# A change to a kernel

A Trainium2 kernel in raw Bass. Each change is traced through the code before it is run; then its result is given, and at the end why.

## The inputs

From the reference program:

~~~python
kernel_name = 'mk_adj_preln_d2_adj_r2_a79ab7'
~~~

The reference program's inputs, by name, type and shape:

~~~text
x: float32 [16, 512, 128]
adj: float32 [512, 512]
L0_gnn_alpha_train: float32 [512]
L0_gnn_w: float32 [128, 128]
L0_gnn_d: float32 [128]
L0_gnn_fc_in_w: float32 [128, 128]
L0_gnn_fc_in_b: float32 [128]
L1_gnn_W: float32 [128, 384]
~~~

## The kernel

This version passes the check below. Parts that the changes do not touch are left out, as marked.

~~~python
import math
from collections import namedtuple
from contextlib import ExitStack
import concourse.bass as bass
# ... lines 5 to 11 stand in the diff
HEADS = 4
HD = D // HEADS
T = N // 128
GB = 4
NG = B // GB
STEPS = 8
DT = 1.0 / STEPS
ROWS = 68
EPS = 1e-5
NEG = -1e30
SCALE = float(HD) ** -0.5
CREDIT = 1
WARM_START = 20
LOOP_BATCHES = 2
def wait(eng, sem, value):
    if isinstance(value, int) and value <= 0:
        return
    eng.wait_ge(sem, value)
def nothing(*_):
    pass
Steps = namedtuple("Steps", "u v z y back tail", defaults=[nothing] * 6)
Programs = namedtuple("Programs", "sync gpsimd scalar vector tensor")
def settle(eng, waits_met):
    eng.sem_inc(waits_met, 1)
def twin(nc, ctx, name, shape):
# ... lines 37 to 46 left out
def split3(eng, psum, pairs, first=True, last=True):
    mm = None
    for n, ((lh, ll), (rh, rl)) in enumerate(pairs):
        eng.matmul(psum, lh, rh, start=(first and n == 0), stop=False)
        eng.matmul(psum, lh, rl, start=False, stop=False)
        mm = eng.matmul(psum, ll, rh, start=False, stop=(last and n == len(pairs) - 1))
# ... lines 53 to 61 left out
def norm_stats(dve, nm, n, src, tiles):
    for t in tiles:
# ... lines 64 to 80 left out
def norm_scale(dve, nm, src, dst, tiles):
    for t in tiles:
        ins = dve.tensor_scalar(dst(t), src(t), nm.mv[:, t, 0:1], nm.std[:, t:t + 1], ALU.subtract, ALU.mult)
# ... lines 84 to 98 left out
def first_norm_load(eng, ln, x, g, b):
    wait(eng, ln.norm.norm_done, GB * g + b - 1)
    eng.dma_start(ln.x_ln[b % 2][:, :, :],
                  batch_of(x, GB * g + b).rearrange("o (p t) d -> p (o t) d", t=T)).then_inc(ln.xl_in[b % 2], 16)
def first_norm_dve(dve, ln, g, b, part):
# ... lines 104 to 109 left out
    elif part == 1:
        norm_var(dve, ln.norm, n)
    elif part == 2:
# ... lines 113 to 118 left out
def first_norm_act(act, ln, g, b):
# ... lines 120 to 124 left out
    act.activation(ln.u0_h[:, b, :, :], ln.u0[:, b, :, :], ACT.Copy).then_inc(ln.u0h_done, 1)
# ... lines 126 to 131 left out
def setup_stage(nc, ctx, sem, x, adj, alpha, w, d, fcw, fcb, wqkv, keep, ln):
    def sb(name, shape, dt=F32):
        return ctx.enter_context(nc.sbuf_tensor(name, shape, dt))
    a_nat = sb("a_nat", [128, T, N])
# ... lines 136 to 144 left out
    p_nat = sb("p_nat", [128, T, N])
    p_h = sb("p_h", [128, T, N], F32R)
    p_l = sb("p_l", [128, T, N], F32R)
# ... lines 148 to 155 left out
    src = sb("src", [128, 3, 3, D])
# ... lines 157 to 159 left out
    s_rows = sb("s_rows", [ROWS, N], F32R)
# ... lines 161 to 200 left out
    def gpsimd(pool):
# ... lines 202 to 229 left out
        for r, at in enumerate((0, 1, 2, 2)):
            cols = f_pad[:, at, r:r + 65:32]
            pool.tensor_scalar(cols, cols, f_b[:, 0:1], None, ALU.add).then_inc(pad_done, 1)
# ... lines 233 to 237 left out
        for k in range(STEPS, -1, -1):
            if STEPS - k in (1, 2, 3, 5):
                pool.wait_ge(q_done, (1, 2, 3, 5).index(STEPS - k) + 1)
# ... lines 241 to 249 left out
    def scalar(act):
# ... lines 251 to 257 left out
        def high_row(t):
            act.wait_ge(p_done, t + 1)
            act.activation(p_h[:, t, :], p_nat[:, t, :], ACT.Copy).then_inc(ph_done, 1)
        def q_copy(n):
            bank, lo, hi = Q_BANKS[n]
            act.wait_ge(q_mm, n + 1)
            act.activation(q_pow[:, lo:hi, :].rearrange("p j e -> p (j e)"), bank, ACT.Copy).then_inc(q_done, 1)
        high_row(0)
        act.wait_ge(wt_mm, 1)
        act.activation(w_t[:, :], ps_w[:, 0:D], ACT.Copy).then_inc(wt_done, 1)
        high_row(1)
        act.wait_ge(d_done, 2)
        act.activation(w_td[:, :], ps_w[:, 0:D], ACT.Copy, scale=d_dt[:, 0:1]).then_inc(wt_done, 1)
# ... lines 271 to 273 left out
        def high_power(k, m):
            act.wait_ge(pow_mm, k * T + m + 1)
            act.activation(keep["pH"][k][:, m, :], bank_p(k, m)[:, :], ACT.Copy).then_inc(pow_h, 1)
# ... lines 277 to 279 left out
        for t in range(T):
            junk = q_bin[:, :, :, :].rearrange("p r i e -> p (r i e)")[:, N * (t % 2):N * (t % 2 + 1)]
            wait(act, sum_done, t - 1)
            act.activation(junk, p_nat[:, t, :], ACT.Copy, accum_out=s_one[:, t:t + 1]).then_inc(sum_done, 1)
        act.wait_ge(sum_done, T)
        act.wait_ge(pick_done, 4)
        for c in pick:
            act.activation(spread(c, 2), three_times(s_one[:, :]), ACT.Copy).then_inc(col_high, 1)
        q_copy(2)
        act.wait_ge(ln.eps_done, 1)
        for n, (k, m) in enumerate(GROUPS):
# ... lines 291 to 295 left out
            elif n // 2 < GB - 1:
                first_norm_act(act, ln, 0, n // 2)
            if n == BIN_AT:
                act.wait_ge(c_mm, 1)
                act.activation(c_rows[:, :], ps_p[0][0:ROWS, 0:3 * D], ACT.Copy).then_inc(c_high, 1)
            if n == SRC_AT:
                act.wait_ge(q_in, 16)
                act.activation(keep["wH"][:, :], w_qkv[:, :], ACT.Copy).then_inc(qw_h, 1)
            if n == SRC_AT + 1:
                for j in range(3):
                    act.wait_ge(r_add, j + 1)
                    act.activation(keep["rH"][:, j, :], src[:, j, :, :].rearrange("p i e -> p (i e)"),
                                   ACT.Copy).then_inc(r_h, 1)
    def scalar_g(act):
        for t in range(T):
            act.wait_ge(g_mm, t + 1)
            act.activation(keep["g"][:, t, :], bank_g(t), ACT.Copy).then_inc(g_done, 1)
    def vector(dve):
# ... lines 314 to 320 left out
        col(dve.tensor_scalar(e_col[:, :], e_col[:, :], 1.0, None, ALU.add))
        col(dve.reciprocal(s_col[:, :], e_col[:, :]))
        col(dve.tensor_scalar(s_col[:, :], s_col[:, :], 0.5 * DT, None, ALU.mult))
        col(dve.tensor_scalar(c_col[:, :], s_col[:, :], -1.0, 1.0 - DT, ALU.mult, ALU.add))
        dve.wait_ge(ident_done, 2)
        def rows(t):
            dve.wait_ge(adj_in[t], 16)
            dst = p_nat[:, t, :].rearrange("p (u q) -> p u q", u=T)
            nat = a_nat[:, t, :].rearrange("p (q u) -> p u q", u=T)
            col(dve.tensor_scalar(dst, nat, s_col[:, t:t + 1], None, ALU.mult))
            diag = p_nat[:, t, t * 128:(t + 1) * 128]
            dve.scalar_tensor_tensor(out=diag, in0=ident[:, :], scalar=c_col[:, t:t + 1], in1=diag,
                                     op0=ALU.mult, op1=ALU.add).then_inc(p_done, 1)
        for t in range(T):
            rows(t)
# ... lines 336 to 341 left out
        def source(j):
# ... lines 343 to 345 left out
            else:
                dve.wait_ge(src_add, 1 + sum(STEPS - i for i in range(1, j)))
            if j in (1, 2, 3, 5):
                dve.wait_ge(q_done, (1, 2, 3, 5).index(j) + 1)
            for k in range(STEPS - j):
                at = src[:, k % 3, k // 3, :]
                dve.scalar_tensor_tensor(out=at, in0=q_pow[:, j, :], scalar=DT * math.comb(k + j, k),
                                         in1=dt_i[:, :] if j == 1 else at, op0=ALU.mult, op1=ALU.add).then_inc(src_add, 1)
# ... lines 354 to 359 left out
        for n, (k, m) in enumerate(GROUPS):
            low(k, m)
            if n == ROWS_AT + 1:
                dve.wait_ge(rs_mm, 1)
                dve.wait_ge(const_done, 6)
                dve.tensor_scalar(s_rows[:, :], ps_w[0:ROWS, :], one[0:ROWS, 0:1], None, ALU.add).then_inc(s_high, 1)
                dve.wait_ge(s_high, 1)
                dve.scalar_tensor_tensor(out=s_rows[32:36, :], in0=ps_w[32:36, :], scalar=one[32:36, 0:1],
                                         in1=s_rows[32:36, :].bitcast(F32), op0=ALU.add,
# ... lines 369 to 378 left out
            if n == SRC_AT:
                dve.wait_ge(src_add, 1 + sum(range(1, STEPS)))
                for j in range(3):
                    dve.wait_ge(r_mm, j + 1)
                    at = src[:, j, :, :].rearrange("p i e -> p (i e)")
                    dve.tensor_tensor(at, ps_c[:, j, 0:3 * D], at, ALU.add).then_inc(r_add, 1)
# ... lines 385 to 387 left out
    def tensor(pe):
# ... lines 389 to 392 left out
        def rows(t):
# ... lines 394 to 402 left out
        rows(0)
        keep_warm(pe, ps_c[:, 2, :], ident, 3)
        rows(1)
        keep_warm(pe, ps_c[:, 2, :], ident, 3)
        rows(2)
        pe.wait_ge(wt_done, 2)
        pe.matmul(Q_BANKS[0][0], w_td[:, :], w_t[:, :], start=True, stop=True).then_inc(q_mm, 1)
        rows(3)
        q_power(1, 1, 1, 2)
        keep_warm(pe, ps_c[:, 2, :], ident, 4)
        def power(k, m):
            if (k, m) != (1, 0):
                pe.wait_ge(pow_l, (k - 1) * T + m + 1)
            rows = slice(m * 128, (m + 1) * 128)
            high, low = keep["pH"][k - 1], keep["pL"][k - 1]
            bank = bank_p(k, m)
            def part(left, right, ready, first=False, last=False):
                for c in range(T):
                    ready(c)
                    mm = pe.matmul(bank[:, :], left[:, c, rows], right[:, c, :],
# ... lines 423 to 439 left out
        def row_sums():
# ... lines 441 to 443 left out
            for part, name in enumerate(("pH", "pL")):
# ... lines 445 to 460 left out
        for n, (k, m) in enumerate(GROUPS):
# ... lines 462 to 484 left out
def ode_stage(nc, ctx, sem, x, adj, x1_dram, qk_dram, v_dram, keep, ln):
    def sb(name, shape, dt=F32):
        return ctx.enter_context(nc.sbuf_tensor(name, shape, dt))
# ... lines 488 to 492 left out
    ht_h = [sb(f"ht_h{i}", [128, N], F32R) for i in range(2)]
    ht_l = [sb(f"ht_l{i}", [128, N], F32R) for i in range(2)]
    qk = [sb(f"qk{i}", [128, 2, N], F32R) for i in range(2)]
    vt, vt_raw = zip(*(twin(nc, ctx, f"vt{i}", [128, N]) for i in range(2)))
    v_nat = sb("v_nat", [128, N])
# ... lines 498 to 500 left out
    ut = sb("ut", [128, 2 * 2 * 3, N], F32R)
    ut_h, ut_l = ([ut[:, 6 * i + 3 * part:6 * i + 3 * part + 3, :] for i in range(2)] for part in range(2))
    v, v_raw = twin(nc, ctx, "v", [128, 3, T, GB, D])
    assert T * GB * D == 4 * N
# ... lines 505 to 528 left out
        sem(n) for n in ("ln2_st", "ln2_var", "ln2_std", "ln2_rs", "ln2_sh"))
# ... lines 530 to 541 left out
    def qk_parts(kind, pair, c):
# ... lines 543 to 545 left out
        return [part[:, 2 + which, :, :].rearrange("p b d -> p (b d)") for part in ((z_h, z_l), (v2_h, v2_l))[pair]]
    SPLIT = [i for i, (kind, _) in enumerate(BACK) if kind in "tqk"]
    VT = [i for i, (kind, _) in enumerate(BACK) if kind == "vt"]
    VN = [i for i, (kind, _) in enumerate(BACK) if kind == "v"]
    def freed(i, pair):
        if i in SPLIT:
            return kl_done, len(SPLIT) * pair + SPLIT.index(i) + 1
        if i in VT:
            return vt_done, len(VT) * pair + VT.index(i) + 1
        return vn_done, len(VN) * pair + VN.index(i) + 1
# ... lines 556 to 568 left out
    def tail_made(item):
        if item in SEQ:
            return k_mm, NB * (PR + 1) - 2 + SEQ.index(item) + 1
        return k_mm, NB * PR + item + 1
    def tail_high(item):
        return kh_done, len(SPLIT) * PR + 2 + HALVES.index(item) + 1
    def tail_low(item):
        return kl_done, len(SPLIT) * PR + 2 + HALVES.index(item) + 1
    def tail_freed(item):
# ... lines 578 to 581 left out
        if item in VN:
            return vn_done, len(VN) * PR + VN.index(item) + 1
        kind, c = item
        return (vt_done, len(VT) * PR + 1 + c + 1) if kind == "vt" else (tv_done, c + 1)
    def tail_bank(item):
        if item in SEQ:
            return SEQ_BANKS[SEQ.index(item) % len(SEQ_BANKS)]
        return HT_BANKS[item[1]] if item in HALVES and item not in EARLY else REST_BANKS[REST.index(item) % len(REST_BANKS)]
# ... lines 590 to 595 left out
    def tail_out_of(item):
# ... lines 597 to 604 left out
        row = 2 * ("q", "k").index(kind)
        return [tail_slab(c)[:, row + part, :] for part in range(2)]
    keep["bank_free"] = [tail_freed(i) for i in (("t", 2), ("k", 3), ("v", 2), ("t", 3), ("vt", 2), ("q", 3), ("vt", 3), ("v", 3))]
    keep["stored"] = [*((s, CREDIT + 16 * 2 * LAST) for s in qk_out), *((s, CREDIT + 32 * 2 * LAST) for s in qk1_out),
                      (v_out, CREDIT + 16 * GB * LAST)]
    keep["saved"] = [*keep["stored"], (x1_out, 16 * GB * LAST), (v_mm, T * B)]
    def group(g, steps, prev=True, following=True):
        def back(pair, lo, hi):
            if prev:
                steps.back(g - 1, pair, lo, hi)
# ... lines 615 to 619 left out
        back(0, 0, 2)
        steps.v(g, GB - 1, following)
        back(0, 2, 8)
        for t in range(T):
            steps.z(g, t)
            if t < 2:
                back(0, 8 + t, 9 + t)
            if t == 2:
                back(1, 0, 2)
        if not last:
            back(1, 2, 8)
        for t in range(T):
            steps.y(g, t)
            if t < 2 and not last:
                back(1, 8 + t, 9 + t)
    def run(eng, steps):
        group(0, steps, prev=False)
        with eng.Fori(1, NG - 1) as g:
# ... lines 638 to 642 left out
    def sync(sp):
# ... lines 644 to 657 left out
        def y_step(g, t):
            if not last_group(g):
                return
            if t == 0:
                wait(sp, ln.u_mm, 3 * B)
                wait(sp, ln.u0l_done, B)
                sp.dma_start(ln.u0[:, :, :, :].rearrange("p b t d -> p b (t d)"),
                             adj.rearrange("(p t) m -> p t m", t=T)).then_inc(keep["adj_in"], 16)
                for s, done in zip((*qk_out, *qk1_out), (16, 16, 32, 32)):
                    wait(sp, s, CREDIT + done * 2 * (LAST - 1))
# ... lines 668 to 671 left out
        def tail():
            def store_qk(b, row, src, done):
                rows = src.shape[1]
                sp.dma_start(batch_of(qk_dram, b)[:, :, row:row + rows, :].rearrange("o p s n -> p (o s) n"),
                             src.bitcast(F32)).then_inc(done, 16)
# ... lines 677 to 680 left out
            for item in [*EARLY, *SEQ]:
                if item in REST:
                    kind, c = BACK[item]
                    b = GB * LAST - 2 + c
                    if kind in ("q", "k"):
# ... lines 686 to 689 left out
                        else:
                            for part, src in enumerate((v2_h, v2_l)):
# ... lines 692 to 700 left out
                if kind in ("q", "k"):
                    row = 2 * ("q", "k").index(kind)
# ... lines 703 to 707 left out
        def back(g, pair, lo, hi):
            for i, (kind, c) in list(enumerate(BACK))[lo:hi]:
                b = 2 * pair + c
                if kind in ("q", "k"):
                    which = 0 if kind == "q" else 1
                    wait(sp, kl_done, len(SPLIT) * (2 * g + pair) + SPLIT.index(i) + 1)
                    if c == 0:
                        dst = batch_of(qk_dram, GB * g + b)[:, :, 2 * which:2 * which + 2, :].rearrange("o p s n -> p (o s) n")
                        sp.dma_start(dst, qk[which][:, :, :].bitcast(F32)).then_inc(qk_out[which], 16)
                    else:
                        for part, src in enumerate(qk_parts(kind, pair, c)):
                            row = 2 * which + part
                            dst = batch_of(qk_dram, GB * g + b)[:, :, row:row + 1, :].rearrange("o p s n -> p (o s n)")
                            sp.dma_start(dst, src.bitcast(F32)).then_inc(qk1_out[which], 16)
                if kind == "v":
                    wait(sp, vn_done, 2 * (2 * g + pair) + c + 1)
                    sp.dma_start(batch_of(v_dram, GB * g + b).rearrange("o p n -> p (o n)"), v_nat[:, :]).then_inc(v_out, 16)
        for s in (*qk_out, *qk1_out, v_out):
            sp.sem_inc(s, CREDIT)
        run(sp, Steps(u=u_step, v=v_step, y=y_step, back=back, tail=tail))
    def gpsimd(pool):
        def v_step(g, b, following):
# ... lines 730 to 736 left out
            pool.tensor_tensor(v[:, 0, :, b, :], v[:, 0, :, b, :], x_res[:, :, :], ALU.add).then_inc(xv_done, 1)
# ... lines 738 to 744 left out
        def tail():
            wait(pool, keep["adj_in"], 16)
            wait(pool, ln.u_mm, 3 * B)
# ... lines 748 to 752 left out
    def scalar(act):
        def u_step(g, b, prev):
            for k in range(3):
# ... lines 756 to 758 left out
                act.activation(ut_h[b % 2][:, k, :], u_bank(b, k)[:, :], ACT.Copy).then_inc(uh_done, 1)
# ... lines 760 to 784 left out
        def tail():
            def high(item):
# ... lines 787 to 791 left out
                elif item[0] == "t":
# ... lines 793 to 798 left out
                act.activation(tail_out_of(item)[0], tail_bank(item)[:, :], ACT.Copy).then_inc(kh_done, 1)
            def rest_vt(i):
# ... lines 801 to 803 left out
                act.activation(vt[c][:, :], tail_bank(i)[:, :], ACT.Copy).then_inc(vt_done, 1)
            def tail_vt(c):
                wait(act, *tail_made(("vt", c)))
                wait(act, *tail_made(LATE[c] if c < 2 else ("v", c - 2)))
                act.activation(vt[c % 2][:, :], tail_bank(("vt", c))[:, :], ACT.Copy).then_inc(vt_done, 1)
            def rest_v(i):
                wait(act, *tail_made(i))
                if BACK[i][1] == 0:
                    wait(act, v_out, CREDIT + 16 * 2 * PR)
                    act.activation(v_nat[:, :], tail_bank(i)[:, :], ACT.Copy).then_inc(vn_done, 1)
                else:
                    wait(act, xv_done, B)
                    act.activation(x_res[:, :, :].rearrange("p t d -> p (t d)"), tail_bank(i)[:, :], ACT.Copy).then_inc(vn_done, 1)
# ... lines 817 to 843 left out
        def v_step(g, b, following):
# ... lines 845 to 853 left out
            act.activation(v2_h[:, :, b, :], v[:, 2, :, b, :], ACT.Copy).then_inc(v2h_done, 1)
        def z_step(g, t):
# ... lines 856 to 861 left out
            act.activation(z_h[:, t, :, :], v[:, 1, t, :, :], ACT.Copy).then_inc(zh_done, 1)
        def back(g, pair, lo, hi):
            pr = 2 * g + pair
            for i, (kind, c) in list(enumerate(BACK))[lo:hi]:
                wait(act, k_mm, NB * pr + i + 1)
                src = BACK_BANKS[i % NK][:, :]
                if kind == "t":
                    if pair:
                        wait(act, k_mm, NB * (pr - 1) + VT[c] + 1)
                    act.activation(ht_h[c][:, :], src, ACT.Copy).then_inc(kh_done, 1)
                elif kind in ("q", "k"):
                    if c == 0:
                        wait(act, qk_out[0 if kind == "q" else 1], CREDIT + 16 * pr)
                    act.activation(qk_parts(kind, pair, c)[0], src, ACT.Copy).then_inc(kh_done, 1)
                elif kind == "vt":
                    if pair:
                        wait(act, k_mm, NB * (pr - 1) + VN[c] + 1)
                    act.activation(vt[c][:, :], src, ACT.Copy).then_inc(vt_done, 1)
                else:
                    wait(act, v_out, CREDIT + 16 * (2 * pr + c))
                    act.activation(v_nat[:, :], src, ACT.Copy).then_inc(vn_done, 1)
        run(act, Steps(u=u_step, v=v_step, back=back, z=z_step, y=y_step, tail=tail))
    def vector(dve):
# ... lines 885 to 912 left out
        def tail():
            def low(item):
                wait(dve, *tail_high(item))
                hi, dst = tail_out_of(item)
                if item not in EARLY and item[0] == "t" and item[1] < 2:
                    wait(dve, *tail_made(VT[item[1]]))
                dve.tensor_tensor(dst, tail_bank(item)[:, :], hi.bitcast(F32), ALU.subtract).then_inc(kl_done, 1)
# ... lines 920 to 948 left out
        def v_step(g, b, following):
            for t in range(T):
# ... lines 951 to 959 left out
                dve.tensor_tensor(v[:, :, t, b, :], ps_v[t % 2][:, 0:3 * D].rearrange("p (j d) -> p j d", j=3),
                                  keep["g"][:, t, :].rearrange("p (j d) -> p j d", j=3), ALU.add).then_inc(v_add, 1)
                if following:
                    first_norm_dve(dve, ln, g + 1, b, t)
        def z_step(g, t):
            wait(dve, z_mm, T * g + t + 1)
            wait(dve, v_add, T * GB * (g + 1))
            dve.tensor_tensor(v[:, 1, t, :, :], ps_z[t % 2][:, :].rearrange("p (b d) -> p b d", b=GB),
                              v[:, 1, t, :, :], ALU.add).then_inc(z_add, 1)
        def y_step(g, t):
            wait(dve, y_mm, T * g + t + 1)
            wait(dve, xv_done, GB * (g + 1))
            dve.tensor_tensor(v[:, 0, t, :, :], ps_z[t % 2][:, :].rearrange("p (b d) -> p b d", b=GB),
                              v[:, 0, t, :, :], ALU.add).then_inc(x1_add, 1)
# ... lines 974 to 976 left out
        def back(g, pair, lo, hi):
            pr = 2 * g + pair
            for i, (kind, c) in list(enumerate(BACK))[lo:hi]:
                if i not in SPLIT:
                    continue
                wait(dve, kh_done, len(SPLIT) * pr + SPLIT.index(i) + 1)
                src = BACK_BANKS[i % NK][:, :]
                if kind == "t":
                    if pair:
                        wait(dve, k_mm, NB * (pr - 1) + VT[c] + 1)
                    dst, high = ht_l[c][:, :], ht_h[c][:, :]
                else:
                    if c == 0:
                        wait(dve, qk_out[0 if kind == "q" else 1], CREDIT + 16 * pr)
                    high, dst = qk_parts(kind, pair, c)
                dve.tensor_tensor(dst, src, high.bitcast(F32), ALU.subtract).then_inc(kl_done, 1)
        run(dve, Steps(u=u_step, v=v_step, back=back, z=z_step, y=y_step, tail=tail))
    def tensor(pe):
# ... lines 995 to 1017 left out
        def v_step(g, b, following):
            nb = GB * g + b
            wait(pe, ul_done, 3 * nb + 3)
            if isinstance(g, int) and (g, b) == (0, 0):
                wait(pe, keep["powers"], 3 * T)
                for s, value in keep["weights"]:
                    wait(pe, s, value)
            for t in range(T):
                wait(pe, v_add, T * nb + t - 1)
                rows = slice(t * 128, (t + 1) * 128)
                split3(pe, ps_v[t % 2][:, 0:3 * D], [((ut_h[b % 2][:, k, rows], ut_l[b % 2][:, k, rows]),
                                                     (keep["rH"][:, k, :], keep["rL"][:, k, :]))
                                                    for k in range(3)]).then_inc(v_mm, 1)
        def cube(g, t, src_h, src_l, high_done, low_done):
            rows = slice(t * 128, (t + 1) * 128)
            high, low = (keep[part][2] for part in ("pH", "pL"))
            for m in range(T):
# ... lines 1035 to 1037 left out
                pe.matmul(ps_z[t % 2][:, :], high[:, m, rows], src, start=(m == 0), stop=False)
                pe.matmul(ps_z[t % 2][:, :], low[:, m, rows], src, start=False, stop=False)
            for m in range(T):
                if t == 0:
                    low_done(m)
                mm = pe.matmul(ps_z[t % 2][:, :], high[:, m, rows], src_l[:, m, :, :].rearrange("p b d -> p (b d)"),
# ... lines 1044 to 1078 left out
        def back(g, pair, lo, hi):
            pr = 2 * g + pair
            for i, (kind, c) in list(enumerate(BACK))[lo:hi]:
# ... lines 1082 to 1084 left out
                elif pair:
                    wait(pe, *freed(max(j for j in range(NB) if j % NK == i), pr - 1))
                if kind == "t":
                    b = 2 * pair + c
# ... lines 1089 to 1091 left out
                elif kind == "v":
# ... lines 1093 to 1101 left out
        def turn(t):
            if t == 0:
                for i in (VT[1], SPLIT[-1]):
                    wait(pe, *freed(i, PR - 1))
                wait(pe, v_add, T * B)
# ... lines 1107 to 1109 left out
        def tail():
# ... lines 1111 to 1119 left out
            def rest(i):
                kind, c = BACK[i]
                n = REST.index(i)
                if n < 2:
                    wait(pe, kl_done, len(SPLIT) * PR + n + 1)
                elif n < 4:
# ... lines 1126 to 1130 left out
            def seq(item):
                n = SEQ.index(item)
# ... lines 1133 to 1149 left out
            turn(1)
            rest(EARLY[1])
            rest(EARLY[2])
            turn(2)
            rest(EARLY[3])
            rest(EARLY[4])
            rest(EARLY[5])
            turn(3)
            for item in SEQ:
                if item in EARLY_SCORES:
                    keep["early_score"](pe, EARLY_SCORES.index(item))
                seq(item)
        run(pe, Steps(u=u_step, v=v_step, back=back, z=z_step, y=y_step, tail=tail))
    return Programs(sync, gpsimd, scalar, vector, tensor)
def load_qk(sp, qk_dram, keep, b, par):
    src = batch_of(qk_dram, b)
    for slot in range(4):
        for st, part in ((keep["q_st"], slot // 2), (keep["k_st"], 2 + slot % 2)):
            sp.dma_start(st[par][HD * slot:HD * (slot + 1), :, :].bitcast(F32),
                         src[:, :, part:part + 1, :].rearrange("o (h e) s n -> e (o s h) n", e=HD)).then_inc(keep["qk_in"][par], 16)
def attention_stage(nc, ctx, sem, x1_dram, qk_dram, v_dram, out, keep):
    def sb(name, shape, dt=F32):
        return ctx.enter_context(nc.sbuf_tensor(name, shape, dt))
    TILES = T * HEADS
# ... lines 1174 to 1185 stand in the diff
    OCOPY_AT, RECIP_AT = 15, 14
    OT_AT, FIN_AT = 3, 5
    HALF = N // 2
    assert sum(PV_AT.values()) == HEADS * T and all(n % HEADS == 0 for n in PV_AT.values())
    PV_RANGE = [(sum(PV_AT.get(i, 0) for i in range(n)), sum(PV_AT.get(i, 0) for i in range(n + 1))) for n in range(TILES)]
    S_BANKS = 3
    S_BANK = [n % S_BANKS for n in range(TILES - 1)] + [1]
    S_BACK = [next(k for k in range(1, TILES) if S_BANK[n - k] == S_BANK[n]) for n in range(TILES)]
    mask, q_st, k_st = keep["pL"][1][:, :, :].bitcast(F32), keep["q_st"], keep["k_st"]
    s_ring, s_raw = keep["s_ring"], keep["s_raw"]
# ... lines 1196 to 1202 stand in the diff
    x1 = [sb(f"x1_{i}", [128, T * D]) for i in range(2)]
    o_t, o_raw = twin(nc, ctx, "o_t", [128, N])
# ... lines 1205 to 1211 stand in the diff
    ps_t = [ctx.enter_context(nc.psum_tensor(f"ps_t{i}", [128, N], F32)) for i in range(T_BANKS)]
    ps_o = ctx.enter_context(nc.psum_tensor("ps_o", [128, N], F32))
    ps_n = ps_o
    last_bank = [ps_s[1], ps_o]
    ident_r = keep["ident_r"]
    waits_met = sem("waits_met2")
    qk_in, mask_done, tail_out = keep["qk_in"], keep["mask_done"], keep["tail_out"]
    TAIL_STORED = 16 * GB * (1 + 2 + 1)
# ... lines 1220 to 1227 stand in the diff
        sem(n) for n in ("last_pv", "last_copy", "last_turn", "last_div", "last_add", "last_out"))
    LAST_B, LAST_PAR = B - 1, (B - 1) % 2
    def run(eng, batch, tail, overlay=False):
        batch(0, 0)
        if overlay:
            for s, value in keep["stored"]:
                wait(eng, s, value)
        batch(1, 1)
        with eng.Fori(0, (B - 4) // LOOP_BATCHES) as turn:
            for k in range(LOOP_BATCHES):
                batch(turn * LOOP_BATCHES + (2 + k), k % 2)
        batch(B - 2, 0)
        batch(B - 1, 1)
# ... lines 1241 to 1255 stand in the diff
        src = ps_t[m % T_BANKS][:, :].rearrange("p (j i) -> p j i", j=T)
        return dst, src
    def sync(sp):
        def load_vx(b, par):
            wait(sp, pv_mm, CREDIT + b - 1)
            sp.dma_start(v_sb[par][:, :, :].rearrange("p t d -> p (t d)"), batch_of(v_dram, b).rearrange("o p n -> p (o n)")).then_inc(v_in[par], 16)
            wait(sp, o_add, CREDIT + b - 1)
            sp.dma_start(x1[par][:, :], batch_of(x1_dram, b).rearrange("o p t d -> p (o t d)")).then_inc(x_in[par], 16)
        def batch(b, par):
            if not (isinstance(b, int) and b in (0, B - 1)):
                wait(sp, s_mm, CREDIT + TILES * b)
                load_qk(sp, qk_dram, keep, b + 1, 1 - par)
            load_vx(b, par)
            if not (isinstance(b, int) and b < 2):
                store(b - 2, par)
        def store(b, par):
            wait(sp, o_add, CREDIT + b + 1)
            sp.dma_start(batch_of(out, b).rearrange("o (p t) d -> p (o t) d", t=T), o_n[par][:, :]).then_inc(o_out[par], 16)
        for s in o_out:
            sp.sem_inc(s, CREDIT)
        for s, value in keep["saved"]:
            wait(sp, s, value)
        batch(0, 0)
        batch(1, 1)
        wait(sp, tail_out, TAIL_STORED)
        with sp.Fori(0, (B - 4) // LOOP_BATCHES) as turn:
            for k in range(LOOP_BATCHES):
                batch(turn * LOOP_BATCHES + (2 + k), k % 2)
        for b in (B - 2, B - 1):
            batch(b, b % 2)
        store(B - 2, 0)
        for half in range(2):
            wait(sp, last_add, half + 1)
            sp.dma_start(batch_of(out, LAST_B).rearrange("o (p t) d -> p (o t) d", t=T)[:, half * T // 2:(half + 1) * T // 2, :],
                         o_n[LAST_PAR][:, half * HALF:(half + 1) * HALF].rearrange("p (t d) -> p t d", d=D)).then_inc(last_out, 16)
        sp.wait_ge(o_out[0], CREDIT + 16 * B // 2)
        sp.wait_ge(o_out[1], CREDIT + 16 * (B // 2 - 1))
        sp.wait_ge(last_out, 32)
    def parity_count(b, par, each):
        if isinstance(b, int):
            return each * (b // 2 + 1)
        assert each % 2 == 0
        return b * (each // 2) + (each // 2) * (2 - par)
    def gpsimd(pool):
        def add(c, cp):
            wait(pool, o_div, CREDIT + c + 1)
            wait(pool, x_in[cp], parity_count(c, cp, 16))
            pool.tensor_tensor(o_n[cp][:, :], o_n[cp][:, :], x1[cp][:, :], ALU.add).then_inc(o_add, 1)
        def batch(b, par):
            if isinstance(b, int) and b == 1:
                for s, value in keep["stored"]:
                    wait(pool, s, value)
            for p in range(FOLDS if started(b, 1) else 0):
# ... lines 1309 to 1344 stand in the diff
                    wait(act, pv_mm, CREDIT + b)
                    wait(act, o_mm, CREDIT + b - 1)
                    act.activation(o_t[:, :], ps_o[:, :], ACT.Copy).then_inc(o_copy, 1)
                wait(act, s_max, TILES * b + n + 1)
                if n == 0:
                    wait(act, rl_done, b - 1)
                total = None if started(b, 1) and n in FOLDED else lsum[par][:, n:n + 1]
# ... lines 1352 to 1358 stand in the diff
            for half in range(2):
                wait(act, last_pv, half + 1)
                act.activation(o_t[:, half * HALF:(half + 1) * HALF], ps_s[2 * half][:, 0:HALF], ACT.Copy).then_inc(last_copy, 1)
        act.sem_inc(o_copy, CREDIT)
        run(act, batch, tail, overlay=True)
    def masked_max(dve, n, b):
        wait(dve, s_mm, CREDIT + TILES * b + n + 1)
        wait(dve, t_mm, TILES * b + n - RING + 1)
        if n in FOLDED and started(b, 1):
            wait(dve, half_done, FOLDS * b + (n - RING) // HEADS + 1)
        settle(dve, waits_met)
        dve.tensor_tensor_reduce(s_ring[:, n % RING, :], ps_s[S_BANK[n]][:, :], mask[:, n // HEADS, :],
                                 -SCALE, 3.0e38, ALU.add, ALU.min, low[:, n:n + 1]).then_inc(s_max, 1)
    def early_max(dve, n):
        dve.wait_ge(mask_done, T)
        masked_max(dve, n, 0)
    def score(pe, n, b, par):
        it, h = divmod(n, HEADS)
        if n == 0:
            wait(pe, qk_in[par], parity_count(b, par, 128))
        if not started(b, 1) and n < S_BANKS:
            wait(pe, *keep["bank_free"][n])
        wait(pe, s_max, TILES * b + n - S_BACK[n] + 1)
        pe.matmul(ps_s[S_BANK[n]][:, :], q_st[par][:, h, it * 128:(it + 1) * 128],
                  k_st[par][:, h, :], start=True, stop=True).then_inc(s_mm, 1)
    def early_score(pe, n):
        if n == 0:
            pe.sem_inc(s_mm, CREDIT)
        score(pe, n, 0, 0)
    keep["early_max"], keep["early_score"] = early_max, early_score
# ... lines 1389 to 1408 stand in the diff
            wait(dve, o_out[cp], CREDIT + parity_count(c, cp, 16) - 16)
            dve.tensor_tensor(o_n[cp][:, :].rearrange("p (a e) -> p a e", e=HD),
                              ps_n[:, :].rearrange("p (a e) -> p a e", e=HD),
                              l_rec[:, :].rearrange("p (a o) -> p a o", o=1).to_broadcast([128, TILES, HD]),
# ... lines 1413 to 1419 stand in the diff
                    recip(b - 1, 1 - par)
                if started(b, 1) or n >= EARLY_TILES:
                    masked_max(dve, n, b)
# ... lines 1423 to 1429 stand in the diff
            copy(late[-1], LAST_B, LAST_PAR)
            recip(LAST_B, LAST_PAR)
            wait(dve, rl_done, B)
            wait(dve, o_out[LAST_PAR], CREDIT + 16 * (LAST_B // 2))
            wait(dve, x_in[LAST_PAR], 16 * (LAST_B // 2 + 1))
            for half in range(2):
                cols = slice(half * HALF, (half + 1) * HALF)
                heads = TILES // 2
                wait(dve, last_turn, half + 1)
                dve.tensor_tensor(o_n[LAST_PAR][:, cols].rearrange("p (a e) -> p a e", e=HD),
                                  last_bank[half][:, cols].rearrange("p (a e) -> p a e", e=HD),
                                  l_rec[:, half * heads:(half + 1) * heads].rearrange("p (a o) -> p a o", o=1).to_broadcast([128, heads, HD]),
                                  ALU.mult).then_inc(last_div, 1)
# ... lines 1443 to 1457 stand in the diff
                            s_raw[:, n % RING, j * 128:(j + 1) * 128], ident_r)
            mm.then_inc(t_mm, 1)
        def turn_out(c):
            wait(pe, o_copy, CREDIT + c + 1)
            for t in range(T):
                mm = turned(pe, ps_n[:, t * 128:(t + 1) * 128], o_raw[:, t * 128:(t + 1) * 128], ident_r)
            mm.then_inc(o_mm, 1)
        def batch(b, par):
            c, cp = b - 1, 1 - par
            for n in range(TILES):
# ... lines 1468 to 1482 stand in the diff
                    mm = pe.matmul(ps_o[cols, :], v_sb[cp][:, j, cols], p_t[cp][:, hh, j, :],
                                   start=(j == 0), stop=(j == T - 1), tile_position=(0, HD * hh))
                    if k == HEADS * T - 1:
                        mm.then_inc(pv_mm, 1)
                if n == OT_AT and started(b, 2):
                    turn_out(b - 2)
        def last_values(half, lo, hi):
            rows = slice(half * HALF, (half + 1) * HALF)
            for j in range(lo, hi):
                for hh in range(HEADS):
                    cols = slice(HD * hh, HD * (hh + 1))
                    mm = pe.matmul(ps_s[2 * half][cols, 0:HALF], v_sb[LAST_PAR][:, j, cols], p_t[LAST_PAR][:, hh, j, rows],
                                   start=(j == 0), stop=(j == T - 1), tile_position=(0, HD * hh))
            if hi == T:
# ... lines 1497 to 1515 stand in the diff
                wait(pe, last_copy, half + 1)
                if half:
                    wait(pe, o_div, CREDIT + LAST_B)
                for t in range(half * T // 2, (half + 1) * T // 2):
                    mm = turned(pe, last_bank[half][:, t * 128:(t + 1) * 128], o_raw[:, t * 128:(t + 1) * 128], ident_r)
                mm.then_inc(last_turn, 1)
        pe.sem_inc(pv_mm, CREDIT)
        pe.sem_inc(o_mm, CREDIT)
        run(pe, batch, tail)
    return Programs(sync, gpsimd, scalar, vector, tensor)
def graph_block(nc, x, adj, alpha, w, d, fcw, fcb, wqkv, out):
    x1_dram = nc.dram_tensor("x1_dram", [B, 128, T, D], F32, kind="Internal").ap()
    qk_dram = nc.dram_tensor("qk_dram", [B, 128, 4, N], F32, kind="Internal").ap()
    v_dram = nc.dram_tensor("v_dram", [B, 128, N], F32, kind="Internal").ap()
    keep = {}
    with ExitStack() as outer:
        keep["ident_r"] = outer.enter_context(nc.sbuf_tensor("ident", [128, 128], F32R))
        keep["ident"] = keep["ident_r"][:, :].bitcast(F32)
        keep["pH"] = [outer.enter_context(nc.sbuf_tensor(f"pH{k}", [128, T, N], F32R)) for k in range(3)]
        keep["pL"] = [outer.enter_context(nc.sbuf_tensor(f"pL{k}", [128, T, N], F32R)) for k in range(3)]
        assert HEADS == T
        keep["q_st"], keep["k_st"] = keep["pH"][0::2], keep["pL"][0::2]
        def sem(name):
            return outer.enter_context(nc.semaphore(name))
# ... lines 1540 to 1543 left out
            def sb(name, shape, dt=F32R):
                return kept.enter_context(nc.sbuf_tensor(name, shape, dt))
# ... lines 1546 to 1582 left out
def kernel(**inputs):
# ... lines 1584 to 1592 left out
    args.append(nc.dram_tensor("out_x", (B, N, D), F32, kind="ExternalOutput").ap())
# ... lines 1594 to 1596 left out
~~~

## The check

Each version is built for the chip and then run in the instruction-level simulator with its race detector on. The run must end, and the outputs must be finite and agree with the reference within bounds. A version can fail by a data race, a semaphore race, a deadlock, NaN or inf, wrong values, a read of memory that it has not written, or a refusal by the build. The simulator fills memory that was never written with NaN and refuses most reads of bytes that still belong to an earlier tile.

## Change 1, to the kernel above

~~~diff
--- before.py
+++ after.py
@@ -5,7 +5,6 @@
 from concourse import mybir
 F32 = mybir.dt.float32
 F32R = mybir.dt.float32r
-AXIS = mybir.AxisListType
 ALU = mybir.AluOpType
 ACT = mybir.ActivationFunctionType
 B, N, D = 16, 512, 128
@@ -1174,12 +1173,11 @@
     RING = 8
     LAG = 5
     T_BANKS = 4
-    COPIER = "DDAAADAADADADADA"
-    ACT_TILES = [n for n in range(TILES) if COPIER[n] == "A"]
-    DVE_TILES = [n for n in range(TILES) if COPIER[n] == "D"]
+    COPIER = ("DDAAADAADDDADADA", "DDAAADAADADADADA")
+    ACT_TILES, DVE_TILES = ([[n for n in range(TILES) if copier[n] == mine] for copier in COPIER] for mine in "AD")
     COPY_AFTER = [3, 3, 0, 0, 0, 2, 0, 1, 1, 1, 1, 0, 2, 0, 2, 0]
     COPY_AT = [n + LAG + after for n, after in enumerate(COPY_AFTER)]
-    for mine in (ACT_TILES, DVE_TILES):
+    for mine in ACT_TILES + DVE_TILES:
         order = [COPY_AT[n] for n in mine]
         assert order == sorted(order) and order[-1] - TILES < order[0]
     PV_AT = {8: 8, 14: 8}
@@ -1196,7 +1194,8 @@
     low = sb("low", [128, TILES])
     FOLDED = [n for n in range(TILES) if n % HEADS < 2]
     FOLDS = len(FOLDED) // 2
-    LEFT = 32
+    QUARTER = N // 4
+    WIDTHS = (32, 16, 8, 4, 2)
     lsum = [sb(f"lsum{i}", [128, TILES]) for i in range(2)]
     l_rec = sb("l_rec", [128, TILES])
     v_sb = [sb(f"v_sb{i}", [128, T, D]) for i in range(2)]
@@ -1205,7 +1204,7 @@
     o_n = [sb(f"o_n{i}", [128, T * D]) for i in range(2)]
     p_t = [sb(f"p_t{i}", [128, HEADS, T, N]) for i in range(2)]
     fold = sb("fold", [128, 2, N // 2])
-    parts = [sb(f"parts{i}", [128, 2 * FOLDS, LEFT]) for i in range(2)]
+    parts = sb("parts", [128, 2 * FOLDS, QUARTER])
     ps_s = [ctx.enter_context(nc.psum_tensor(f"ps_s{i}", [128, N], F32)) for i in (1, 2, 0)]
     ps_s.insert(0, ps_s.pop())
     EARLY_TILES = 2
@@ -1220,8 +1219,8 @@
     v_in = [sem(f"v_in{i}") for i in range(2)]
     x_in = [sem(f"x_in{i}") for i in range(2)]
     s_mm, s_max, p_done, t_mm, t_act, t_dve = (sem(n) for n in ("s_mm", "s_max", "p_done", "t_mm", "t_act", "t_dve"))
-    half_done, quarter_done, eighth_done, parts_done, sums_done = (
-        sem(n) for n in ("half_done", "quarter_done", "eighth_done", "parts_done", "sums_done"))
+    half_done, quarter_done, eighth_done, fold_done, sums_done = (
+        sem(n) for n in ("half_done", "quarter_done", "eighth_done", "fold_done", "sums_done"))
     pv_mm, o_copy, o_mm, rl_done, o_div, o_add = (sem(n) for n in ("pv_mm", "o_copy", "o_mm", "rl_done", "o_div", "o_add"))
     o_out = [sem(f"o_out{i}") for i in range(2)]
     last_pv, last_copy, last_turn, last_div, last_add, last_out = (
@@ -1241,15 +1240,16 @@
         tail()
     def started(b, ago):
         return not (isinstance(b, int) and b < ago)
-    def copied(n, b):
-        if n in ACT_TILES:
-            return t_act, len(ACT_TILES) * b + ACT_TILES.index(n) + 1
-        return t_dve, len(DVE_TILES) * b + DVE_TILES.index(n) + 1
-    def tiles_before(n, mine):
-        return [(m, COPY_AT[m] // TILES) for m in mine if COPY_AT[m] % TILES == n]
+    COPIES = 2
+    def copied(n, b, par):
+        mine, done = (ACT_TILES, t_act) if n in ACT_TILES[par] else (DVE_TILES, t_dve)
+        pair = sum(len(tiles) for tiles in mine)
+        return done, pair * (b - par) + COPIES * (par * len(mine[0]) + mine[par].index(n) + 1)
+    def tiles_before(n, mine, par):
+        return [(m, back) for back in (1, 0) for m in mine[(par + back) % 2] if COPY_AT[m] == back * TILES + n]
     def copy_tile(eng, m, b, par):
         wait(eng, t_mm, TILES * b + m + 1)
-        if m in (ACT_TILES[0], DVE_TILES[0]):
+        if m in (ACT_TILES[par][0], DVE_TILES[par][0]):
             wait(eng, pv_mm, CREDIT + b - 1)
         it, h = divmod(m, HEADS)
         dst = p_t[par][:, h, :, it * 128:(it + 1) * 128]
@@ -1309,36 +1309,50 @@
                 row_sums(b, par, p)
                 if p == 1 and started(b, 2):
                     add(b - 2, par)
+            if started(b, 1):
+                last_folds(b, par)
         def row_sums(b, par, p):
             n, k = FOLDED[2 * p], FOLDS * b + p
             pair = s_ring[:, n % RING:n % RING + 2, :]
+            rows = slice(2 * p, 2 * p + 2)
             wait(pool, p_done, TILES * b + n + 2)
-            wait(pool, parts_done, k)
+            wait(pool, quarter_done, k)
             pool.tensor_tensor(fold[:, :, :], pair[:, :, 0:N // 2], pair[:, :, N // 2:N], ALU.add).then_inc(half_done, 1)
             wait(pool, half_done, k + 1)
-            pool.tensor_tensor(fold[:, :, 0:N // 4], fold[:, :, 0:N // 4], fold[:, :, N // 4:N // 2],
+            if p == 0:
+                wait(pool, sums_done, CREDIT + b - 1)
+            pool.tensor_tensor(parts[:, rows, :], fold[:, :, 0:QUARTER], fold[:, :, QUARTER:2 * QUARTER],
                                ALU.add).then_inc(quarter_done, 1)
-            wait(pool, quarter_done, k + 1)
-            pool.tensor_tensor(fold[:, :, 0:N // 8], fold[:, :, 0:N // 8], fold[:, :, N // 8:N // 4],
-                               ALU.add).then_inc(eighth_done, 1)
-            wait(pool, eighth_done, k + 1)
-            if p == 0:
-                wait(pool, sums_done, CREDIT + b - 2)
-            pool.tensor_tensor(parts[par][:, 2 * p:2 * p + 2, :], fold[:, :, 0:LEFT], fold[:, :, LEFT:2 * LEFT],
-                               ALU.add).then_inc(parts_done, 1)
+            if p % 2:
+                rows = slice(2 * p - 2, 2 * p + 2)
+                wait(pool, quarter_done, k + 1)
+                pool.tensor_tensor(parts[:, rows, 0:QUARTER // 2], parts[:, rows, 0:QUARTER // 2],
+                                   parts[:, rows, QUARTER // 2:QUARTER], ALU.add).then_inc(eighth_done, 1)
+        def last_folds(b, par):
+            wait(pool, eighth_done, (FOLDS * b) // 2 + FOLDS // 2)
+            for level, width in enumerate(WIDTHS):
+                wait(pool, fold_done, len(WIDTHS) * b + level)
+                pool.tensor_tensor(parts[:, :, 0:width], parts[:, :, 0:width], parts[:, :, width:2 * width],
+                                   ALU.add).then_inc(fold_done, 1)
+            wait(pool, fold_done, len(WIDTHS) * (b + 1))
+            wait(pool, rl_done, b - 1)
+            pool.tensor_tensor(lsum[par][:, :].rearrange("p (a k) -> p a k", k=HEADS)[:, :, 0:2],
+                               parts[:, :, 0].rearrange("p (a k) -> p a k", k=2),
+                               parts[:, :, 1].rearrange("p (a k) -> p a k", k=2), ALU.add).then_inc(sums_done, 1)
         def tail():
             add(B - 2, 0)
         pool.sem_inc(o_add, CREDIT)
-        for s in (half_done, quarter_done, eighth_done, parts_done):
-            pool.sem_inc(s, FOLDS)
+        for s, credit in ((half_done, FOLDS), (quarter_done, FOLDS), (eighth_done, FOLDS // 2),
+                          (fold_done, len(WIDTHS)), (sums_done, CREDIT)):
+            pool.sem_inc(s, credit)
         run(pool, batch, tail)
     def scalar(act):
         def copy(m, b, par):
             dst, src = copy_tile(act, m, b, par)
-            act.activation(dst, src, ACT.Copy).then_inc(t_act, 1)
+            act.activation(dst, src, ACT.Copy).then_inc(t_act, COPIES)
         def batch(b, par):
             for n in range(TILES):
-                for m, back in tiles_before(n, ACT_TILES):
+                for m, back in tiles_before(n, ACT_TILES, par):
                     if started(b, back):
                         copy(m, b - back, (par + back) % 2)
                 if n == OCOPY_AT and started(b, 1):
@@ -1352,7 +1366,7 @@
                 act.activation(s_ring[:, n % RING, :], s_ring[:, n % RING, :], ACT.Exp,
                                bias=low[:, n:n + 1], scale=-1.0, accum_out=total).then_inc(p_done, 1)
         def tail():
-            for m in ACT_TILES:
+            for m in ACT_TILES[LAST_PAR]:
                 if COPY_AT[m] >= TILES:
                     copy(m, LAST_B, LAST_PAR)
             wait(act, o_mm, CREDIT + LAST_B)
@@ -1389,20 +1403,12 @@
     def vector(dve):
         def copy(m, b, par):
             dst, src = copy_tile(dve, m, b, par)
-            dve.tensor_copy(dst, src).then_inc(t_dve, 1)
+            dve.tensor_copy(dst, src).then_inc(t_dve, COPIES)
         def recip(c, cp):
-            if started(c, 1):
-                fold_rest(c, cp)
+            wait(dve, sums_done, CREDIT + c)
             wait(dve, p_done, TILES * (c + 1))
             wait(dve, o_div, CREDIT + c)
             dve.reciprocal(l_rec[:, :], lsum[cp][:, :]).then_inc(rl_done, 1)
-        def fold_rest(c, cp):
-            wait(dve, parts_done, FOLDS * (c + 1))
-            wait(dve, rl_done, c)
-            dve.tensor_reduce(lsum[cp][:, :].rearrange("p (a k) -> p a k", k=HEADS)[:, :, 0:2],
-                              parts[cp][:, :, :].rearrange("p (a k) e -> p a k e", k=2),
-                              AXIS.X, ALU.add).then_inc(sums_done, 1)
-            wait(dve, sums_done, CREDIT + c)
         def finish(c, cp):
             wait(dve, rl_done, c + 1)
             wait(dve, o_mm, CREDIT + c + 1)
@@ -1413,7 +1419,7 @@
                               ALU.mult).then_inc(o_div, 1)
         def batch(b, par):
             for n in range(TILES):
-                for m, back in tiles_before(n, DVE_TILES):
+                for m, back in tiles_before(n, DVE_TILES, par):
                     if started(b, back):
                         copy(m, b - back, (par + back) % 2)
                 if n == RECIP_AT and started(b, 1):
@@ -1423,7 +1429,7 @@
                 if n == FIN_AT and started(b, 2):
                     finish(b - 2, par)
         def tail():
-            late = [m for m in DVE_TILES if COPY_AT[m] >= TILES]
+            late = [m for m in DVE_TILES[LAST_PAR] if COPY_AT[m] >= TILES]
             for m in late[:-1]:
                 copy(m, LAST_B, LAST_PAR)
             finish(B - 2, 0)
@@ -1443,15 +1449,14 @@
                 wait(dve, last_div, half + 1)
                 dve.tensor_tensor(o_n[LAST_PAR][:, cols], o_n[LAST_PAR][:, cols], x1[LAST_PAR][:, cols], ALU.add).then_inc(last_add, 1)
         dve.sem_inc(o_div, CREDIT)
-        dve.sem_inc(sums_done, CREDIT)
         run(dve, batch, tail, overlay=True)
     def tensor(pe):
-        def transposes(n, b):
+        def transposes(n, b, par):
             wait(pe, p_done, TILES * b + n + 1)
             if isinstance(b, int) and b == 0 and n < T_BANKS:
                 s, value = keep["bank_free"][S_BANKS + n]
             else:
-                s, value = copied(n - T_BANKS, b) if n >= T_BANKS else copied(n - T_BANKS + TILES, b - 1)
+                s, value = copied(n - T_BANKS, b, par) if n >= T_BANKS else copied(n - T_BANKS + TILES, b - 1, 1 - par)
             wait(pe, s, value)
             for j in range(T):
                 mm = turned(pe, ps_t[n % T_BANKS][:, j * 128:(j + 1) * 128],
@@ -1468,15 +1473,15 @@
                 if started(b, 1) or n >= EARLY_TILES:
                     score(pe, n, b, par)
                 if n >= LAG:
-                    transposes(n - LAG, b)
+                    transposes(n - LAG, b, par)
                 elif started(b, 1):
-                    transposes(TILES + n - LAG, c)
+                    transposes(TILES + n - LAG, c, cp)
                 for k in range(*PV_RANGE[n]) if started(b, 1) else ():
                     j, hh = divmod(k, HEADS)
                     if k == 0:
                         wait(pe, *keep["bank_free"][S_BANKS + T_BANKS])
-                        for m in (ACT_TILES[-1], DVE_TILES[-1]):
-                            wait(pe, *copied(m, c))
+                        for mine in (ACT_TILES, DVE_TILES):
+                            wait(pe, *copied(mine[cp][-1], c, cp))
                         wait(pe, v_in[cp], parity_count(c, cp, 16))
                         wait(pe, o_div, CREDIT + c)
                     cols = slice(HD * hh, HD * (hh + 1))
@@ -1497,19 +1502,19 @@
                 mm.then_inc(last_pv, 1)
         def tail():
             early = TILES // 2 - 1
-            transposes(TILES - LAG, LAST_B)
+            transposes(TILES - LAG, LAST_B, LAST_PAR)
             turn_out(B - 2)
-            transposes(TILES - LAG + 1, LAST_B)
+            transposes(TILES - LAG + 1, LAST_B, LAST_PAR)
             for mine in (ACT_TILES, DVE_TILES):
-                wait(pe, *copied(max(m for m in mine if m <= early), LAST_B))
+                wait(pe, *copied(max(m for m in mine[LAST_PAR] if m <= early), LAST_B, LAST_PAR))
             wait(pe, v_in[LAST_PAR], 16 * (LAST_B // 2 + 1))
             wait(pe, s_max, TILES * LAST_B + 13)
             last_values(0, 0, T // 2)
             for n in range(TILES - LAG + 2, TILES):
-                transposes(n, LAST_B)
+                transposes(n, LAST_B, LAST_PAR)
             last_values(0, T // 2, T)
-            for m in (ACT_TILES[-1], DVE_TILES[-1]):
-                wait(pe, *copied(m, LAST_B))
+            for mine in (ACT_TILES, DVE_TILES):
+                wait(pe, *copied(mine[LAST_PAR][-1], LAST_B, LAST_PAR))
             wait(pe, s_max, TILES * B)
             last_values(1, 0, T)
             for half in range(2):
~~~

### Trace

1. The hunks, in order:
   - `AXIS` is removed.
   - `COPIER` becomes two strings, so `ACT_TILES` and `DVE_TILES` become lists indexed by parity.
   - `LEFT` is replaced by `QUARTER` = 128 and `WIDTHS`.
   - `parts` changes from two [128, 8, 32] buffers to one [128, 8, 128] buffer.
   - Semaphore `parts_done` becomes `fold_done`.
   - `copied`, `tiles_before` and `copy_tile` take parity; `t_act` and `t_dve` step by `COPIES` = 2.
   - `row_sums` is rebuilt and `last_folds` is added on GpSimd, writing `lsum`; credits change.
   - `fold_rest` leaves VectorE; `recip` now waits on `sums_done` itself.
   - `transposes` and the value waits on TensorE pass parity.

2. Tile lists.
   - Parity 0: A = 2,3,4,6,7,11,13,15 (8 tiles); D = 0,1,5,8,9,10,12,14 (8).
   - Parity 1: A also has 9 (9 tiles); D lacks it (7).
   - `COPY_AT` = 8,9,7,8,9,12,11,13,14,15,16,16,19,18,21,20.
   - A0 gives 7,8,9,11,13,16,18,20 and D0 gives 8,9,12,14,15,16,19,21. Both are sorted, with 4 < 7 and 5 < 8.
   - A1 and D1 are the old lists. The assertions hold, and across batches the last late slot (n=4 or 5) precedes the first slot of either parity.

3. Does `copied` agree with the real counts?
   - For A, `pair` = 17; for D, 15.
   - Batch 0, tile 2: 0 + 2*(0+0+1) = 2.
   - Batch 1, tile 2: 17*0 + 2*(8+1) = 18, which is 16 from batch 0 plus 2.
   - Batch 2, tile 2: 17*2 + 2 = 36, against 2*(8+9) = 34 earlier plus 2.
   - Batch 15, tile 15: 17*14 + 2*(8+9) = 272 = 17*16. D at batch 15, tile 14: 15*14 + 2*(8+7) = 240.
   - Every value is exact, and a wait cannot be met one copy early because steps are 2 and targets are even.

4. Does `tiles_before` visit the right copies? `back` = 1 takes `mine[(par+1)%2]`, the previous batch's parity, and the caller passes `copy(m, b - back, (par + back) % 2)`. At n=0 of batch 2, D takes tile 10 of batch 1 and A takes tile 11. At n=15 of batch 2, D takes tile 9 with `back` 0; at n=15 of batch 3, A does. In the tail `ACT_TILES[LAST_PAR]` holds 11,13,15 late and D holds 10,12,14. The loop body alternates k%2 as `par`, matching b.

5. Can moving tile 9 to VectorE lock the engines? At n=15 VectorE waits for `t_mm` of tile 9. TensorE issues those transposes at n=14, needing `p_done` of tile 9 and `copied(5)`, a VectorE copy at n=12. Score 14 before it needs only `s_max` of tile 11. None of these needs VectorE past n=14, so no loop forms. Tile 13's transposes wait on `copied(9)`, which names `t_dve` for even batches, so bank 1 of `ps_t` is not overwritten during its read.

6. First-copy guard: `m in (ACT_TILES[par][0], DVE_TILES[par][0])` is tiles 2 and 0 for both parities, with `pv_mm` at `CREDIT + b - 1`, which is the values of batch b-2 done. That frees `p_t[par]`. The value waits use tiles 15 and 14 of `cp`, the last copies on each engine, hence all copies. In the tail, `early` = 7 selects tiles 7 and 5.

7. GpSimd chain, batch 1 (`FOLDS` = 4).
   - p=0: k=4; `quarter_done` has credit 4. The half op brings `half_done` to 5, the wait is for 5, and then `sums_done` must reach 1, its credit. The quarter op writes `parts` rows 0–1 and brings `quarter_done` to 5.
   - p=1: waits 5 before `fold` is rewritten, writes rows 2–3 and reaches 6, then waits 6 before the eighth op on rows 0–3, columns 0–63 plus 64–127.
   - p=3 does rows 4–7. `eighth_done` goes 2 → 4.
   - The Trainium skill's GPSIMD page warns that consecutive Pool instructions are no barrier across cores; here every dependent pair has a semaphore wait as well, and each lane stays in its partition.

8. `last_folds` waits `eighth_done` at 4*1//2 + 2 = 4. Levels wait `fold_done` 5,6,7,8,9 with credit 5; widths 32,16,8,4,2 reduce 64 columns to 2. The final op waits for 10, adds columns 0 and 1. Output `lsum` viewed as [128,4,2] takes columns 4a and 4a+1; row 2p+i comes from tile 4p+i, so they agree. In-place operands have identical first-input and output addresses and a disjoint second input. At b=15 the `eighth_done` target is 32, against credit 2 plus 15*2 = 32.

9. Can a single `parts` be overwritten early? Batch 2's p=0 waits `sums_done` at 1+2-1 = 2, posted by batch 1's last op, which itself follows all folds. Later rows follow in the quarter chain. Closed by `wait(pool, sums_done, CREDIT + b - 1)`.

10. `lsum` ownership. Batch 0 is fully accumulated by ScalarE, with no GpSimd write. For b=2, `lsum[0]` is overwritten after `rl_done` ≥ 1, the reciprocal of batch 0. `recip(c)` waits `sums_done` ≥ 1+c: c=0 is the credit alone, c=15 is 16, met by the 15th op. `p_done` covers the ScalarE columns. For the removed `fold_rest`, its `rl_done` wait on VectorE served the same engine's write and goes with it.

11. Could GpSimd lock? `last_folds(b)` needs only tiles of batch b and reciprocal b-2, and VectorE waits for it at n=14 of batch b+1. The `add` at p=1 needs `finish(b-2)` at n=5, unchanged. The last batch's folds need `rl_done` 14, given in batch 14.

12. Legality. All GpSimd operands are SBUF. `then_inc(t_act, 2)` is a step other than one on a compute instruction; the Trainium skill's quick reference gives compute semaphores as stepping by 1, without stating a refusal. `(FOLDS * b) // 2` divides a loop expression, where `parity_count` multiplies instead; what the expression type does with it is not in printed code. Growth in SBUF is 4096 − 2048 = 2 KiB, and the total cannot be formed. Remaining uses of `AXIS` would sit in left-out lines; the printed use goes with `fold_rest`.

13. Weighing: every count, buffer reuse and order traced closes. The riskiest new access is the quarter write into the single `parts`, closed by the `sums_done` wait. What remains is builder acceptance of the division and the step of 2. The forecast is a pass, with a build refusal as the chief alternative.

Verdict before the run: it passes the check (chance of passing: 79 in 100).

### Result

The version passed the check. It also gave the right result on a Trainium2 chip.

## Why change 1 passed

A near version failed with a data race:

~~~text
PsumBankConflict: PSUM bank conflict (core 0): Activation READ(ps_t1) and the earlier DVE READ(ps_t1) both use PSUM bank 4, partitions 0-31, and nothing orders them: the earlier instruction is DVE instruction #663 and engine Activation is only synchronized with DVE instructions through #662.
Prior Instruction I-3562 : DVE TensorCopy wait:S[t_mm]>=10 out=[dt.float32@p_t0_set+3328:[[8192, 128], [512, 2], [1, 128]]] in=[dt.float32@ps_t1_set+256:[[512, 128], [1, 256]]]  update:S[t_dve]++1
[cut]
~~~

From that version to this one (the hunks that bear on the fault; 5 others are left out):

~~~diff
--- before.py
+++ after.py
@@ -1174,10 +1174,9 @@
     LAG = 5
     T_BANKS = 4
-    COPIER = "DDAAADAADBDADADA"
-    ACT_TILES = [n for n in range(TILES) if COPIER[n] in "AB"]
-    DVE_TILES = [n for n in range(TILES) if COPIER[n] in "DB"]
+    COPIER = ("DDAAADAADDDADADA", "DDAAADAADADADADA")
+    ACT_TILES, DVE_TILES = ([[n for n in range(TILES) if copier[n] == mine] for copier in COPIER] for mine in "AD")
     COPY_AFTER = [3, 3, 0, 0, 0, 2, 0, 1, 1, 1, 1, 0, 2, 0, 2, 0]
     COPY_AT = [n + LAG + after for n, after in enumerate(COPY_AFTER)]
-    for mine in (ACT_TILES, DVE_TILES):
+    for mine in ACT_TILES + DVE_TILES:
         order = [COPY_AT[n] for n in mine]
         assert order == sorted(order) and order[-1] - TILES < order[0]
@@ -1242,22 +1241,18 @@
     def started(b, ago):
         return not (isinstance(b, int) and b < ago)
-    def copied(n, b, mine):
-        return t_act if mine is ACT_TILES else t_dve, len(mine) * b + mine.index(n) + 1
-    def wait_copied(pe, n, b):
-        for mine in (ACT_TILES, DVE_TILES):
-            if n in mine:
-                wait(pe, *copied(n, b, mine))
-    def tiles_before(n, mine):
-        return [(m, COPY_AT[m] // TILES) for m in mine if COPY_AT[m] % TILES == n]
-    def copy_tile(eng, m, b, par, mine):
+    COPIES = 2
+    def copied(n, b, par):
+        mine, done = (ACT_TILES, t_act) if n in ACT_TILES[par] else (DVE_TILES, t_dve)
+        pair = sum(len(tiles) for tiles in mine)
+        return done, pair * (b - par) + COPIES * (par * len(mine[0]) + mine[par].index(n) + 1)
+    def tiles_before(n, mine, par):
+        return [(m, back) for back in (1, 0) for m in mine[(par + back) % 2] if COPY_AT[m] == back * TILES + n]
+    def copy_tile(eng, m, b, par):
         wait(eng, t_mm, TILES * b + m + 1)
-        if m in (ACT_TILES[0], DVE_TILES[0]):
+        if m in (ACT_TILES[par][0], DVE_TILES[par][0]):
             wait(eng, pv_mm, CREDIT + b - 1)
         it, h = divmod(m, HEADS)
         dst = p_t[par][:, h, :, it * 128:(it + 1) * 128]
         src = ps_t[m % T_BANKS][:, :].rearrange("p (j i) -> p j i", j=T)
-        if COPIER[m] == "B":
-            blocks = slice(0, T // 2) if mine is ACT_TILES else slice(T // 2, T)
-            return dst[:, blocks, :], src[:, blocks, :]
         return dst, src
     def sync(sp):
@@ -1354,9 +1349,9 @@
     def scalar(act):
         def copy(m, b, par):
-            dst, src = copy_tile(act, m, b, par, ACT_TILES)
-            act.activation(dst, src, ACT.Copy).then_inc(t_act, 1)
+            dst, src = copy_tile(act, m, b, par)
+            act.activation(dst, src, ACT.Copy).then_inc(t_act, COPIES)
         def batch(b, par):
             for n in range(TILES):
-                for m, back in tiles_before(n, ACT_TILES):
+                for m, back in tiles_before(n, ACT_TILES, par):
                     if started(b, back):
                         copy(m, b - back, (par + back) % 2)
@@ -1408,6 +1403,6 @@
     def vector(dve):
         def copy(m, b, par):
-            dst, src = copy_tile(dve, m, b, par, DVE_TILES)
-            dve.tensor_copy(dst, src).then_inc(t_dve, 1)
+            dst, src = copy_tile(dve, m, b, par)
+            dve.tensor_copy(dst, src).then_inc(t_dve, COPIES)
         def recip(c, cp):
             wait(dve, sums_done, CREDIT + c)
@@ -1457,12 +1452,11 @@
         run(dve, batch, tail, overlay=True)
     def tensor(pe):
-        def transposes(n, b):
+        def transposes(n, b, par):
             wait(pe, p_done, TILES * b + n + 1)
             if isinstance(b, int) and b == 0 and n < T_BANKS:
-                wait(pe, *keep["bank_free"][S_BANKS + n])
-            elif n >= T_BANKS:
-                wait_copied(pe, n - T_BANKS, b)
+                s, value = keep["bank_free"][S_BANKS + n]
             else:
-                wait_copied(pe, n - T_BANKS + TILES, b - 1)
+                s, value = copied(n - T_BANKS, b, par) if n >= T_BANKS else copied(n - T_BANKS + TILES, b - 1, 1 - par)
+            wait(pe, s, value)
             for j in range(T):
                 mm = turned(pe, ps_t[n % T_BANKS][:, j * 128:(j + 1) * 128],
~~~

The likeliest place to break was tile 9's copy out of `ps_t[m % T_BANKS]`, that is `ps_t1`.

In the near version `COPIER` marks tile 9 "B", so it stands in both tile lists, and `copy_tile` gives Activation blocks 0–1 and DVE blocks 2–3 of the same bank. Both halves wait for the same `t_mm` value and for nothing from each other. The message fits: the DVE copy waits `t_mm>=10` and reads `ps_t1_set+256`, the second half. The Activation instruction is cut from the message, but the code leaves only the first half of the same tile: Activation's other tile in this bank is 13, whose transposes wait through `wait_copied` for both halves of tile 9.

The rule is on the skill's PSUM page: two engines on one bank and quadrant at once collide, reads against reads included, even in disjoint columns.

Here each batch's string gives every tile one owner, and only the batch parity moves tile 9. Readers of successive tiles in one bank are ordered through TensorE: `transposes` waits for `copied(n - T_BANKS, b, par)` before refilling the bank, and the next reader waits for that fill's `t_mm`. The unequal lists hold because `copied` uses `pair * (b - par)`: 17 for Activation, 15 for DVE, with each copy adding 2. Thus batch 15 ends at 272 and 240, exactly the increments made.

The trace in hindsight. Steps 2, 3 and 5 carry the pass: disjoint tile lists within each parity, exact counts, and tile 13's wait on `copied(9)`.

Step 5 closes the overwrite of `ps_t1`, but no step asks whether Activation and DVE could read one bank together, the near version's failure. Step 13 ranked the single `parts` highest; the printed hunks of the near diff do not touch that buffer.

The result settles step 12's doubts: the build took `(FOLDS * b) // 2` and `then_inc(t_act, COPIES)` with `COPIES` = 2, and no remaining use of `AXIS` broke it. Step 12's remark on `AXIS` and the division's handling rested on unprinted code.

To carry over. When PSUM evacuation is shared out between ScalarE and VectorE, check that no bank is read by both without an order, even in disjoint columns. Where ownership alternates by batch, recount the semaphore targets for both parities.
